# A change to a kernel

A Trainium2 kernel in raw Bass. Each change is traced through the code before it is run; then its result is given, and at the end why.

## The inputs

The reference program's inputs, by name, type and shape:

~~~text
x: float32 [4, 1024, 256]
ctx_1024: float32 [4, 64, 256]
g_xattn: float32 [1]
g_ffn: float32 [1]
L0_xattn_Wq: float32 [256, 256]
L0_xattn_Wk: float32 [256, 256]
L0_xattn_Wv: float32 [256, 256]
L0_xattn_gru_wih: float32 [768, 256]
L0_xattn_gru_whh: float32 [768, 256]
L0_xattn_gru_bih: float32 [768]
L0_xattn_gru_bhh: float32 [768]
L0_xattn_slot_norm_w: float32 [256]
L0_xattn_input_norm_w: float32 [256]
L0_ffn_gate_w: float32 [16, 256]
L0_ffn_up_w: float32 [16, 1024, 256]
L0_ffn_up_b: float32 [16, 1024]
L0_ffn_gw: float32 [16, 1024, 256]
L0_ffn_gb: float32 [16, 1024]
L0_ffn_down_w: float32 [16, 256, 1024]
L0_ffn_down_b: float32 [16, 256]
L0_ffn_sh_gate_w: float32 [512, 256]
L0_ffn_sh_up_w: float32 [512, 256]
L0_ffn_sh_down_w: float32 [256, 512]
~~~

## The kernel

This version passes the check below. Parts that the changes do not touch are left out, as marked.

~~~python
import concourse.bass as bass
from concourse import mybir
from contextlib import ExitStack
F32 = mybir.dt.float32
F32R = mybir.dt.float32r
F16 = mybir.dt.float16
I32 = mybir.dt.int32
U32 = mybir.dt.uint32
ALU = mybir.AluOpType
ACT = mybir.ActivationFunctionType
AX = mybir.AxisListType.X
P = 128
GROUP = 512
BLK = GROUP // P
# ... lines 15 to 33 left out
def flamingo_kernel(nc, x, ctx_tok, tanh_in, wq, wk_t, wv_t, wih_t, whh_t, vectors, gate_t,
                    w_expert, gate_b, up_b, down_b, w_shared, out):
    T, D = x.shape
# ... lines 37 to 39 left out
    KC = D // P
    G = T // GROUP
# ... lines 42 to 44 left out
    SCALE = float(D) ** -0.5
# ... lines 46 to 51 left out
    E = gate_t.shape[1]
# ... lines 53 to 61 left out
    ROW = D + E
# ... lines 63 to 72 left out
    with ExitStack() as whole:
# ... lines 74 to 95 left out
        O = 544
# ... lines 97 to 99 left out
        vw_hi = att("vw_hi", [P, PAIRS, 2, 3 * D], F32R)
        whh_hi = att("whh_hi", [P, KC, 3 * D], F32R)
        whh_lo = att("whh_lo", [P, KC, 3 * D], F32R)
# ... lines 103 to 106 left out
        vw_lo = att("vw_lo", [P, PAIRS, 2, 3 * D], F32R)
# ... lines 108 to 145 left out
        before = before_end("before", [P, P])
# ... lines 147 to 175 left out
        idx_out = small_place("idx_out", [P, BLK], U32)
        weight = small_place("weight", [P, BLK, 1])
# ... lines 178 to 190 left out
        got = after_attn("got", [P, BLK, ROW])
        y = after_attn("y", [P, BLK, D])
# ... lines 193 to 201 left out
        wih_sb = late_slots[0]("wih_sb", [P, KC, 3 * D])
        ctx_sb = late_slots[0]("ctx_sb", [P, M // P, D])
        whh_sb = late_slots[1]("whh_sb", [P, KC, 3 * D])
        ctx_sq = late_slots[1]("ctx_sq", [P, M // P, D])
        wk_sb = late_slots[2]("wk_sb", [P, KC, D])
        wq_sb = late_slots[2]("wq_sb", [P, KC, D])
        wv_sb = late_slots[2]("wv_sb", [P, KC, D])
# ... lines 209 to 214 left out
        vw_f = [place(f"vw_f{pair}", [P, 3 * D]) for pair, place in enumerate((gates, later_attn))]
        vw_own = [place(f"vw_own{pair}", [P, 3 * D], F32R) for pair, place in enumerate((gates, later_attn))]
# ... lines 217 to 240 left out
        b_down = Region(O + 181248, O + 197632)("b_down", [P, E, D])
        side = ps("side", [P, 2, 512])
        ssq = side[:, 0, :]
# ... lines 244 to 250 left out
        def sum_squares(pe, run, pair, g4, wait_read=None):
            pe.wait_ge(s_sq, run + 1)
# ... lines 253 to 266 left out
        W = 3 * D // 2
# ... lines 268 to 283 left out
        e_w = sem("e_w")
# ... lines 285 to 290 left out
        def x_blk(g, b):
            c0 = g * GROUP + b % 2 * D
            return x_raw[:, b // 2, c0:c0 + D]
        wide = ps("wide", [P, 4, 512])
        down = ps("down", [P, 2, 512])
        with ExitStack() as main:
            gate_banks = wide
            gate_r, gate_z, gate_h, gate_x = (gate_banks[:, i, :] for i in range(4))
            score = down
            rms_b = side[:, 1, :]
            csum_t = rms_b[:, P:P + NB]
            small = side[:, 0, :]
            logit = side[:, 1, :]
            egate, eup, edown, exps = wide[:, 0:2, :], wide[:, 2:4, :], down, side
            m_r, m_z, m_h, m_x = (sem(f"m_{n}") for n in "rzhx")
            a_r, a_z, a_h, a_n = (sem(f"a_{n}") for n in "rzhn")
            v_q = sem("v_q")
            v_pre, v_mix, v_new = (sem(f"v_{n}") for n in ("pre", "mix", "new"))
            v_ms = sem("v_ms")
            v_rms = sem("v_rms")
            v_rmsd = sem("v_rmsd")
            m_rmst = sem("m_rmst")
            v_diag = sem("v_diag")
            m_score, m_rms, m_csum = sem("m_score"), sem("m_rms"), sem("m_csum")
            a_rms = sem("a_rms")
            v_recd, m_rect, v_dia2, m_rec = (sem(n) for n in ("v_recd", "m_rect", "v_dia2", "m_rec"))
            v_mul, v_top, v_neg, a_exp, v_rden, v_rsum = (sem(n) for n in
                                                          ("v_mul", "v_top", "v_neg", "a_exp", "v_rden", "v_rsum"))
            v_rec, v_attn, a_attn, v_alo = sem("v_rec"), sem("v_attn"), sem("a_attn"), sem("v_alo")
            d_attn = [sem(f"d_attn{h}") for h in range(2)]
            d_first = sem("d_first")
            DMA_ATTN = 2 * 2 * 16
            v_sh1 = sem("v_sh1")
            n_x1 = sem("n_x1")
# ... lines 325 to 332 stand in the diff
                first = FIRST.index(g) % 2 * KC
                return wide[:, first:first + KC, :]
            def normed(g):
                if g in NORM_BY_VECTOR:
                    return n_x, NORM_BY_VECTOR.index(g) + 1
                return n_x1, NORM_BY_SCALAR.index(g) + 1
            def norm_of(g):
                return (mv0, rstd0, shift0) if g < G1 else (mv1, rstd1, shift1)
            UNITS = 2 * G
            def tokens(pair, g4):
                g = pair * GPP + g4
                return slice(g * GROUP, (g + 1) * GROUP)
            LAST = ITERS - 1
            RUN_UNITS = ITERS * UNITS
            TURN = LAST * UNITS + 2 * GPP
            rows = nc.dram_tensor("token_rows", (T, ROW), F32, kind="Internal").ap()
            ids = nc.dram_tensor("token_ids", (E, CAP), U32, kind="Internal").ap()
            idv = ids.rearrange("(q f) (a b) -> a f q b", f=BLK, b=BW)
            hrows = rows[:, 0:D].rearrange("(g b p) d -> g p b d", b=BLK, p=P)
            orows = out.rearrange("(g b p) d -> g p b d", b=BLK, p=P)
            l_w = [sem("l_w0"), sem("l_w1")]
            l_idx, p_idx, g_in_, w_y = sem("l_idx"), sem("p_idx"), sem("gathered"), sem("w_y")
            hg = work[:, 0:4, :].rearrange("p a t -> p (a t)").rearrange("p (s b d) -> p s b d", b=BLK, d=D)
            x_ring = work[:, 4:8, :].rearrange("p a t -> p (a t)").rearrange("p (s b d) -> p s b d", b=BLK, d=D)
            above = work[:, 0, :]
            tie = work[:, 1, :]
            count = work[:, 2, :]
            taken = work[:, 3, :]
            slot = work[:, 4, :]
# ... lines 362 to 366 left out
            flat_got = got[:, :, :].rearrange("p b c -> p (b c)")
# ... lines 368 to 385 left out
            v_x1, v_st, v_ln, a_norm, v_norm = (
                sem(n) for n in ("v_x1", "v_st", "v_ln", "a_norm", "v_norm"))
# ... lines 388 to 397 left out
            p_out, p_step, p_sums = sem("p_out"), sem("p_step"), sem("p_sums")
            g_add = sem("scattered")
            t_xt, a_xt, v_xt, v_wt = sem("t_xt"), sem("a_xt"), sem("v_xt"), sem("v_wt")
            a_w, v_w = sem("a_w"), sem("v_w")
            k_g, k_u, k_silu, k_hid, k_hi, k_lo, k_dn = (sem(f"k_{n}") for n in ("g", "u", "silu", "hid", "hi", "lo", "dn"))
            k_out, k_yo = sem("k_out"), sem("k_yo")
            def last_sums(j):
                return exps[:, 0, 0:D] if j == BLK - 1 else edown[:, j // 2, (j % 2) * D:(j % 2 + 1) * D]
# ... lines 406 to 411 left out
            def slot_banks(g):
                return (down, down, side, side, down, down, down, wide[:, 2:4, :])[g]
            def h_banks(g):
                return (side, side, side, side, side, down, wide[:, 0:2, :], down)[g]
# ... lines 416 to 429 left out
            def _(sp):
                def load_raw(g):
                    for k in range(KC):
                        sp.dma_start(x_raw[:, k, group_of(g)].rearrange("p (c d) -> p c d", d=D),
# ... lines 434 to 468 left out
                def load_x(g):
# ... lines 470 to 473 left out
                    else:
                        sp.wait_ge(v_x1, g - 1)
                    for k in range(KC):
                        sp.dma_start(x_part(g, k), xv[g][:, :, k * P:(k + 1) * P]).then_inc(l_x[g], 16)
                def store_x1(g):
                    sp.wait_ge(v_x1, g + 1)
# ... lines 480 to 531 left out
                srows = rows[:, D:ROW].rearrange("(g c p) e -> c p g e", c=BLK, p=P)
# ... lines 533 to 540 left out
                sp.wait_ge(g_in_, 16 * BLK)
                sp.dma_start(raw[:, HALF_F:FE, :], w_expert[0, :, HALF_F:FE, :]).then_inc(l_w[1], 16)
                sp.dma_start(b_down[:, :, :], down_b.rearrange("(a e) d -> a e d", a=1).to_broadcast([P, E, D]))\
# ... lines 544 to 547 left out
                with sp.Fori(0, E - 1) as e:
                    for h in range(2):
                        sp.wait_ge(a_w, e * FE + (h + 1) * HALF_F)
                        sp.wait_ge(v_w, e * FE + (h + 1) * HALF_F)
                        sp.dma_start(raw[:, half_slice(h), :],
                                     w_expert[bass.ds(e + 1, 1), :, half_slice(h), :].rearrange("a p f n -> p (a f) n"))\
                            .then_inc(l_w[h], 16)
            @block.gpsimd
            def _(pool):
# ... lines 557 to 593 left out
                pool.wait_ge(n_x, 2)
                for b in range(B):
                    lo = (b % 2) * MB
                    pool.wait_ge(a_whi, 1 + b)
                    nc.gpsimd.tensor_tensor(kq_lo[:, :, b, lo:lo + MB], kq_f[:, :, b * MB:(b + 1) * MB],
                                            kq_hi[:, :, b, lo:lo + MB].bitcast(F32), ALU.subtract).then_inc(p_wlo, 1)
                pool.wait_ge(l_whh, 16)
                nc.gpsimd.tensor_copy(whh_hi[:, :, :], whh_sb[:, :, :]).then_inc(p_wlo, 1)
                pool.wait_ge(p_wlo, B + 1)
                nc.gpsimd.tensor_tensor(whh_lo[:, :, :], whh_sb[:, :, :], whh_hi[:, :, :].bitcast(F32),
                                        ALU.subtract).then_inc(p_wlo, 1)
                for pair in range(PAIRS):
                    pool.wait_ge(a_own, pair + 1)
                    if pair == 1:
                        pool.wait_ge(v_dia2, 1)
                    nc.gpsimd.tensor_tensor(vw_f[pair][:, :].bitcast(F32R), vw_f[pair][:, :],
                                            vw_own[pair][:, :].bitcast(F32), ALU.subtract).then_inc(p_own, 1)
                def low_of(g, run):
                    sl = slice(g * GROUP, (g + 1) * GROUP)
                    pool.wait_ge(s_hi, run + 1)
                    nc.gpsimd.tensor_tensor(slots_lo[:, :, sl], slots[:, :, sl], slots_hi[:, :, sl].bitcast(F32),
                                            ALU.subtract).then_inc(s_lo, 1)
                for g in POOL_LOW:
                    low_of(g, g)
                pool.wait_ge(s_lo, G)
                pool.sem_inc(s_sqk, G)
                pool.sem_inc(s_sq, G)
                for it in range(ITERS - 1):
                    for g in range(G):
# ... lines 623 to 628 stand in the diff
                        low_of(g, run)
                def iota_select(dst, src, op, fill, base):
                    nc.gpsimd.affine_select(out=dst[:, :], in_=src[:, :], compare_op=op, fill=fill, base=base,
                                            pattern=[[1, P]], channel_multiplier=-1).then_inc(p2, 1)
                def shared_lo(f):
                    if f == 0:
                        pool.wait_ge(v_pre, LAST * UNITS + 2 * GPP + 3)
                    else:
                        pool.wait_ge(v_pre, LAST * UNITS + 2 * (GPP + f) + 2)
                    pool.wait_ge(t_tok, GPP + f)
                    pool.wait_ge(a_sh, f + 1)
                    nc.gpsimd.tensor_tensor(sh_lo[:, f, :], sh_full[:, f, :], sh_hi[:, f, :].bitcast(F32),
                                            ALU.subtract).then_inc(p_sh, 1)
                pool.wait_ge(m_x, TURN)
                pool.wait_ge(v_alo, 2 * PAIRS * ITERS)
                nc.gpsimd.memset(gw_hi[:, :, :].bitcast(F32), 0.0).then_inc(p2, 1)
                nc.gpsimd.memset(gw_lo[:, :, :].bitcast(F32), 0.0).then_inc(p2, 1)
                nc.gpsimd.memset(same_e[:, :], 0.0).then_inc(p2, 1)
                nc.gpsimd.memset(neg_f[:, :], 0.0).then_inc(p_neg, 1)
                for u in range(32):
                    nc.gpsimd.memset(bit_f[:, u:u + 1], float(1 << (29 - u)) if u < 30 else 0.0)
                    last = nc.gpsimd.memset(bit_i[:, u:u + 1], 1 << (28 - u) if u < 29 else 0)
                last.then_inc(p_bit, 1)
                pool.wait_ge(p_neg, 1)
                nc.gpsimd.affine_select(out=neg_f[:, :], in_=neg_f[:, :], compare_op=ALU.not_equal, fill=-1.0,
                                        base=0, pattern=[[-1, P]], channel_multiplier=1).then_inc(p_neg, 1)
                pool.wait_ge(p_neg, 2)
                nc.gpsimd.tensor_copy(neg_i[:, :], neg_f[:, :]).then_inc(p_neg, 1)
                pool.wait_ge(l_gw, 16)
# ... lines 658 to 681 left out
                pool.wait_ge(w_x1, 16 * KC * G)
                for g in range(G - 2):
                    add_y(g)
                pool.wait_ge(l_idx, 16)
                pool.wait_ge(w_score, 16 * BLK)
                for i in range(2):
                    pool.wait_ge(w_rows[i], 16 * G // 2)
                nc.gpsimd.tensor_copy(idx_in[:, :], idx_all[:, 0, :]).then_inc(p_idx, 1)
                pool.wait_ge(p_idx, 1)
                for j in range(BLK):
                    pool.indirect_dma_start(got[:, j, :], None, rows,
                                            bass.IndirectOffsetOnAxis(idx_in[:, j:j + 1], 0)).then_inc(g_in_, 16)
                add_y(G - 2)
                add_y(G - 1)
                def gather(e):
                    nc.gpsimd.tensor_copy(idx_in[:, :], idx_all[:, bass.ds(e, 1), :].rearrange("p a j -> p (a j)"))\
                        .then_inc(p_idx, 1)
                    pool.wait_ge(p_idx, e + 1)
                    pool.sem_inc(p_step, 1)
                    for j in range(BLK):
                        pool.indirect_dma_start(got[:, j, :], None, rows,
                                                bass.IndirectOffsetOnAxis(idx_in[:, j:j + 1], 0)).then_inc(g_in_, 16)
                def turn_of(e, more):
                    pool.wait_ge(g_in_, 16 * BLK * (e + 1))
                    pool.sem_inc(p_step, 1)
                    nc.gpsimd.tensor_copy(idx_out[:, :], idx_in[:, :]).then_inc(p_out, 1)
                    if more:
                        pool.wait_ge(p_out, e + 1)
                        pool.wait_ge(t_xt, e + 1)
# ... lines 711 to 724 stand in the diff
                pool.sem_inc(p_sums, 1)
                with pool.Fori(0, E - 1) as e:
                    turn_of(e, True)
                turn_of(E - 1, False)
            @block.tensor
            def _(pe):
                def gru_unit(it, pair, g4, c, between=None, parts=("first", "second", "attention"), early=None):
                    u = it * UNITS + (pair * GPP + g4) * 2 + c
                    sl = tokens(pair, g4)
                    b = g4 // 2
                    half = slice((g4 % 2) * GROUP, (g4 % 2 + 1) * GROUP)
                    if c == 0:
                        pe.wait_ge(s_hi, it * G + pair * GPP + g4 + 1)
                        pe.wait_ge(s_lo, it * G + pair * GPP + g4 + 1)
                    def from_slots(out, f, stop, ks=range(KC)):
                        n = ks[0] * 3
                        for k in ks:
                            for w, s in ((whh_hi, slots_hi), (whh_hi, slots_lo), (whh_lo, slots_hi)):
                                n += 1
                                last = nc.tensor.matmul(out[:, :], w[:, k, f * P:(f + 1) * P], s[:, k, sl],
                                                        start=(n == 1), stop=(stop and n == 3 * KC))
                        return last
                    def from_attention(out, f, start):
                        cols = slice(f * P, (f + 1) * P)
                        nc.tensor.matmul(out[:, :], vw_hi[:, pair, b, cols], attn[:, pair, b, half],
                                         start=start, stop=False)
                        return nc.tensor.matmul(out[:, :], vw_lo[:, pair, b, cols], attn[:, pair, b, half],
                                                start=False, stop=True)
                    def wait_attention():
# ... lines 754 to 791 left out
                    from_attention(gate_x, 4 + c, True).then_inc(m_x, 1)
# ... lines 793 to 810 left out
                def spread_rms(s, h):
                    if h == 0:
                        pe.wait_ge(v_diag, s + 1)
                    else:
                        pe.wait_ge(a_rms, 2 * s + 1)
                    if s == 0:
                        pe.wait_ge(a_pick, 1)
                    nc.tensor.matmul(rms_b[:, :], pick_group[:, h, :], spread[:, :, :].rearrange("p b t -> p (b t)"),
                                     start=True, stop=True).then_inc(m_rms, 1)
# ... lines 820 to 825 left out
                def turn_rec(s):
                    pe.wait_ge(v_recd, s + 1)
# ... lines 828 to 833 left out
                def half_iteration(it, pair, softmax, more):
                    s = 2 * it + pair + 1
                    turn = softmax and not more
# ... lines 837 to 843 left out
                    gru_unit(it, pair, 1, 0, (lambda: spread_rms(s, 0)) if softmax else None)
                    if softmax:
                        spread_rms(s, 1)
                    gru_unit(it, pair, 1, 1)
                    if more:
                        sum_squares(pe, first_run, pair, 0, (v_ms, s + 1))
                    if turn:
                        turn_slots(0, (v_mul, 2 * s + 2))
                    gru_unit(it, pair, 2, 0, (lambda: column_sums(s)) if softmax else None)
                    def spread_after_slots():
                        if turn:
                            pe.wait_ge(v_x1, 1)
# ... lines 856 to 858 left out
                    if more:
                        sum_squares(pe, first_run + 1, pair, 1, (v_ms, s + 1))
                    if turn:
                        turn_slots(1, (v_attn, 2 * s + 2))
                    gru_unit(it, pair, 3, 0)
                    gru_unit(it, pair, 3, 1, (lambda: turn_slots(2, (v_dia2, s + 1))) if turn else None)
                    if more:
# ... lines 866 to 886 left out
                def turn_slots(g, *free):
                    pe.wait_ge(v_new, LAST * G + g + 2)
                    for wait in free:
                        pe.wait_ge(*wait)
                    for k in range(KC):
                        last = turn_block(g, k)
                    last.then_inc(t_tok, 1)
                pe.wait_ge(c_pool, C_IDENT)
                pe.wait_ge(l_ctx, 16)
                for t in range(M // P):
                    for k in range(KC):
                        last = nc.tensor.transpose(small_banks[0][:, k * M + t * P:k * M + (t + 1) * P],
                                                   ctx_sb[:, t, k * P:(k + 1) * P], ident[:, :])
                last.then_inc(t_pn, 1)
                def project(bank, w, x_):
                    for j in range(KC):
                        for k in range(KC):
                            last = nc.tensor.matmul(bank[:, j * M:(j + 1) * M], w[:, k, j * P:(j + 1) * P],
                                                    x_[:, k, :], start=(k == 0), stop=(k == KC - 1))
                    last.then_inc(m_w, 1)
                def value_weights(n):
                    for k in range(KC):
                        last = nc.tensor.matmul(small_banks[vw_bank[n]][:, 0:W], vp_t[:, k, (n // 2) * P:(n // 2 + 1) * P],
                                                wih_sb[:, k, (n % 2) * W:(n % 2 + 1) * W],
                                                start=(k == 0), stop=(k == KC - 1))
                    last.then_inc(m_w, 1)
                pe.wait_ge(w_pn, 1)
                pe.wait_ge(l_wk, 16)
                project(small_banks[1], wk_sb, pn_t)
                pe.wait_ge(l_wv, 16)
                project(small_banks[2], wv_sb, pn_t)
                pe.wait_ge(e_w, 1)
                pe.wait_ge(l_wq, 16)
                project(small_banks[0], wq_sb, kp_t)
                turn_first(0)
                turn_first(2)
# ... lines 923 to 948 stand in the diff
                gru_unit(0, 0, 0, 1, lambda: turn_first(4))
                turn_rms(1)
                turn_first(5)
                gru_unit(0, 0, 1, 0, lambda: turn_first(6))
                spread_rms(1, 0)
                turn_first(7)
                gru_unit(0, 0, 1, 1, lambda: spread_rms(1, 1))
                pe.wait_ge(s_s0, G)
                scores(1, 1, (G - 1, G))
                sum_squares(pe, G, 0, 0, (v_ms, 2))
                gru_unit(0, 0, 2, 0)
                gru_unit(0, 0, 2, 1)
                sum_squares(pe, G + 1, 0, 1, (v_ms, 2))
                gru_unit(0, 0, 3, 0, lambda: column_sums(1))
                gru_unit(0, 0, 3, 1, lambda: spread_rec(1), early=lambda: turn_rec(1))
                sum_squares(pe, G + 2, 0, 2, (v_ms, 2))
                half_iteration(0, 1, True, True)
                half_iteration(1, 0, True, True)
                half_iteration(1, 1, True, True)
                half_iteration(ITERS - 1, 0, True, False)
                def turn_h(g, *free):
                    if g < G - 1:
                        pe.wait_ge(a_norm, g + 1)
                    else:
                        pe.wait_ge(v_norm, 1)
                    for wait in free:
                        pe.wait_ge(*wait)
                    for b in range(BLK):
                        for k in range(KC):
# ... lines 978 to 992 left out
                def into_hidden(n, g, f, between=None):
                    sl = bass.ds(g * GROUP, GROUP)
# ... lines 995 to 1006 left out
                def out_of_hidden(n, g, f):
                    pe.wait_ge(v_lo, n + 1)
                    if f == 0:
                        pe.wait_ge(a_y, g + 1)
                    for b in range(BLK):
                        tok = slice(b * P, (b + 1) * P)
                        for m, (h, w) in enumerate(((hid_hi, sh_hi), (hid_lo, sh_hi), (hid_hi, sh_lo))):
                            last = nc.tensor.matmul(down[:, b // 2, (b % 2) * D:(b % 2 + 1) * D], h[:, f, tok],
                                                    w[:, f, 4 * P:6 * P], start=(f == 0 and m == 0 and b % 2 == 0),
                                                    stop=(f == FS - 1 and m == 2), skip_group_check=True)
                    last.then_inc(m_dn, 1)
                def body(g, f, between=None):
                    n = g * FS + f
                    into_hidden(n + LAG, g + (f + LAG) // FS, (f + LAG) % FS, between)
                    out_of_hidden(n, g, f)
                def counting_body(g, f):
                    u = (g * FS + f) * 2 + LAG
                    body(g, f, lambda: count_product(u))
                    count_product(u + 1)
                def count_product(u):
                    pe.wait_ge(v_cnt, u + 1)
                    count_mm().then_inc(m_cnt, 1)
                pe.sem_inc(m_dn, FS)
                pe.sem_inc(k_dn, FE)
                def subtract_hi(g):
                    pe.wait_ge(a_hh, g + 1)
                    for k in range(KC):
                        last = nc.tensor.matmul(h_banks(g)[:, k, :], neg_i[:, :], slots_hi[:, k, group_of(g)],
                                                start=False, stop=True, skip_group_check=True)
                    last.then_inc(m_sub, 1)
                gru_unit(LAST, 1, 0, 0)
                gru_unit(LAST, 1, 0, 1, lambda: turn_slots(3, (v_x1, 3)))
                gru_unit(LAST, 1, 1, 0)
# ... lines 1040 to 1052 stand in the diff
                turn_slots(6, (v_x1, 6))
                turn_h(4, (a_hlo, 4))
                gru_unit(LAST, 1, 3, 1, lambda: subtract_hi(4))
                turn_h(5, (v_x1, 7))
                pe.wait_ge(p_gw, 2)
                pe.wait_ge(a_hlo, 5)
                router(0)
                turn_h(6, (a_r, RUN_UNITS + 1), (a_z, RUN_UNITS + 1))
                router(1)
                subtract_hi(5)
                pe.wait_ge(v_half, 1)
                pe.wait_ge(a_h, RUN_UNITS + 1)
                turn_block(G - 1, 0).then_inc(t_tok, 1)
                subtract_hi(6)
                pe.wait_ge(v_new, LAST * G + G + 1)
                pe.wait_ge(v_pre, RUN_UNITS + 1)
                turn_block(G - 1, 1).then_inc(t_tok, 1)
                for g in range(2, 7):
                    router(g)
                pe.wait_ge(p_sh, FS)
                turn_h(7, (a_hlo, 6))
                into_hidden(0, 0, 0)
                router(7).then_inc(m_log, 1)
                pe.wait_ge(p2, 3 + 2 * G + 6)
                into_hidden(1, 0, 1, lambda: count_product(0))
                for c in range(BLK):
                    last = nc.tensor.transpose(logit[:, c * P:(c + 1) * P], sg[:, c * P:(c + 1) * P], ident[:, :])
                last.then_inc(t_score, 1)
                count_product(1)
                with pe.Fori(0, G_BIS) as g:
# ... lines 1083 to 1118 left out
                def turn_rows(e):
                    pe.wait_ge(g_in_, 16 * BLK * (e + 1))
                    for k in range(KC):
                        for j in range(BLK):
                            last = nc.tensor.transpose(exps[:, k, j * P:(j + 1) * P], got[:, j, k * P:(k + 1) * P],
                                                       ident[:, :])
                    last.then_inc(t_xt, 1)
# ... lines 1126 to 1138 left out
                def out_of_expert(e, f):
                    n = e * FE + f
                    pe.wait_ge(k_lo, n + 1)
                    if f == 0:
                        pe.wait_ge(a_y, G + 1)
                        pe.wait_ge(k_out, BLK * e + 1)
                    for j in range(BLK):
                        tok = slice(j * P, (j + 1) * P)
                        for m, (h, w) in enumerate(((hid_hi, w_hi), (hid_lo, w_hi), (hid_hi, w_lo))):
                            last = nc.tensor.matmul(edown[:, j // 2, (j % 2) * D:(j % 2 + 1) * D], h[:, f % RING, tok],
# ... lines 1149 to 1151 left out
                def expert(e, more):
# ... lines 1153 to 1158 left out
                    if more:
# ... lines 1160 to 1180 left out
                def out_of_last(e, m, blocks=range(2)):
# ... lines 1182 to 1184 left out
                    if m == 0:
                        pe.wait_ge(k_out, BLK * e + 1)
# ... lines 1187 to 1216 left out
            def _(act):
# ... lines 1218 to 1241 left out
                def copy_rms(s, h, first=False):
                    act.wait_ge(m_rms, 2 * s + h + 1)
                    if not first:
                        act.wait_ge(d_attn[h], DMA_ATTN * s)
                    nc.scalar.activation(rms_c[:, h, :], rms_b[:, :], ACT.Copy).then_inc(a_rms, 1)
                def exponentials(s):
                    act.wait_ge(v_neg, s + 1)
                    nc.scalar.activation(expo[:, :], expo[:, :], ACT.Exp, bias=neg_top[:, :],
                                         scale=ctx_rstd[:, s % 2:s % 2 + 1], accum_out=den[:, :]).then_inc(a_exp, 1)
# ... lines 1251 to 1254 left out
                def half_iteration(it, pair, softmax, more=True):
                    s = 2 * it + pair + 1
                    def high(g4):
                        return (lambda: slots_high(it, pair, g4),) if more else ()
# ... lines 1259 to 1266 left out
                    if softmax:
                        gru_unit(it, pair, 1, 0, lambda: copy_rms(s, 0), high(0), (lambda: copy_rms(s, 1),))
                        gru_unit(it, pair, 1, 1, None, (lambda: exponentials(s),))
# ... lines 1270 to 1274 left out
                    to_sigmoid = () if more else (lambda: nc.scalar.preload_act_table(ACT.Sigmoid),)
# ... lines 1276 to 1297 left out
                def value_weights(n):
                    act.wait_ge(m_w, 4 + n)
                    nc.scalar.activation(vw_f[n // 2][:, (n % 2) * W:(n % 2 + 1) * W], small_banks[vw_bank[n]][:, 0:W],
                                         ACT.Copy, scale=ctx_rstd[:, n // 2:n // 2 + 1]).then_inc(e_w, 1)
                def own_weights(pair):
                    act.wait_ge(e_w, 5 + 2 * pair)
# ... lines 1304 to 1314 left out
                act.wait_ge(t_pn, 1)
                act.wait_ge(l_vec, 16)
                for k in range(KC):
                    last = nc.scalar.activation(pn_t[:, k, :], small_banks[0][:, k * M:(k + 1) * M], ACT.Copy,
                                                scale=vecs[:, 14 + k:15 + k])
                last.then_inc(w_pn, 1)
                act.wait_ge(m_w, 1)
                nc.scalar.activation(kp_t[:, :, :], small_banks[1], ACT.Copy).then_inc(e_w, 1)
                act.wait_ge(m_w, 2)
                nc.scalar.activation(vp_t[:, :, :], small_banks[2], ACT.Copy).then_inc(e_w, 1)
                act.wait_ge(c_pool, C_PICK)
                for r in (0, LOW):
                    last = nc.scalar.activation(pick_group[r:r + NB, :, :], pick_f[:, :, :], ACT.Copy)
                last.then_inc(a_pick, 1)
                normalise(1)
                act.wait_ge(m_w, 3)
                act.wait_ge(v_vec, 1)
                for k in range(KC):
                    last = nc.scalar.activation(kq_f[:, k, :], small_banks[0][:, k * M:(k + 1) * M], ACT.Copy,
                                                scale=scaled_w[:, k:k + 1])
                last.then_inc(e_w, 1)
                act.wait_ge(e_w, 3)
                act.wait_ge(c_pool, C_KQ)
                for b in range(B):
                    lo = (b % 2) * MB
                    nc.scalar.activation(kq_hi[:, :, b, lo:lo + MB], kq_f[:, :, b * MB:(b + 1) * MB],
                                         ACT.Copy).then_inc(a_whi, 1)
                normalise(3, range(0, 2))
                first_high(0)
# ... lines 1344 to 1358 stand in the diff
                attention_hi(0, 0)
                attention_hi(0, 1)
                act.wait_ge(v_alo, 1)
                for b in range(2):
                    act.dma_start(attn[rows_of(1 - b), 0, b, 0:GROUP].bitcast(F32), expo[rows_of(b), 0:GROUP])\
                        .then_inc(d_attn[0] if b else d_first, 16)
                act.wait_ge(v_bias, 1)
                gru_unit(0, 0, 0, 0, None, (), (lambda: normalise(6),))
                gru_unit(0, 0, 0, 1, None, (lambda: first_slots(5),), (lambda: normalise(7),))
                gru_unit(0, 0, 1, 0, lambda: first_slots(6), (lambda: copy_rms(1, 0), lambda: first_slots(7)))
                gru_unit(0, 0, 1, 1, None, (lambda: copy_rms(1, 1), new_high))
                gru_unit(0, 0, 2, 0, None, (lambda: slots_high(0, 0, 1),))
                gru_unit(0, 0, 2, 1, lambda: exponentials(1))
                gru_unit(0, 0, 3, 0, None, (lambda: slots_high(0, 0, 2),))
                gru_unit(0, 0, 3, 1, None, (lambda: attention_hi(1, 0), lambda: attention_hi(1, 1)))
                half_iteration(0, 1, True)
                half_iteration(1, 0, True)
                half_iteration(1, 1, True)
                half_iteration(ITERS - 1, 0, True, more=False)
                def shared_hi(f):
                    act.wait_ge(l_sh, 16)
                    nc.scalar.activation(sh_hi[:, f, :], sh_full[:, f, :], ACT.Copy).then_inc(a_sh, 1)
                def normalise_x1(g):
                    act.wait_ge(v_ln, CHAIN_OF[g] + 1)
                    if g >= 2:
                        act.wait_ge(w_rows[g % 2], 16 * (g // 2))
                        act.wait_ge(t_h, g - 1)
                    elif g == 0:
                        for moved in d_attn:
# ... lines 1388 to 1407 left out
                def scale_sums(g):
# ... lines 1409 to 1411 left out
                    nc.scalar.activation(y[:, :, :].rearrange("p b d -> p (b d)"),
                                         down[:, :, :].rearrange("p a c -> p (a c)"), ACT.Copy,
# ... lines 1414 to 1460 left out
                def rows_hi(e):
                    act.wait_ge(t_xt, e + 1)
                    nc.scalar.activation(xt_hi[:, :, :], exps[:, :, :], ACT.Copy).then_inc(a_xt, 1)
                def expert(e, more):
                    for f in range(FE):
# ... lines 1466 to 1468 left out
                        nc.scalar.activation(silu[:, f % 2, :], egate[:, f % 2, :], ACT.Silu,
                                             bias=b_gate[:, bass.ds(e, 1), f:f + 1].rearrange("p a b -> p (a b)"))\
# ... lines 1471 to 1473 left out
                        elif more:
# ... lines 1475 to 1478 left out
                    if more:
# ... lines 1480 to 1500 left out
            def _(dve):
                def gru_group(it, pair, g4, first=(), second=()):
                    g = it * G + pair * GPP + g4
                    sl = tokens(pair, g4)
                    for c, between in enumerate((first, second)):
# ... lines 1506 to 1512 left out
                        nc.vector.tensor_tensor(pre[:, :], pre[:, :], gate_x[:, :], ALU.add).then_inc(v_pre, 1)
# ... lines 1514 to 1524 left out
                def token_rms(s, pair):
                    dve.wait_ge(s_ss, GPP * (s + 1))
                    cols = slice(pair * GPP * BLK, (pair + 1) * GPP * BLK)
                    nc.vector.tensor_scalar(ms[:, :], ssq[:, cols], 1.0 / D, RMS_EPS, ALU.mult,
# ... lines 1529 to 1551 left out
                def scale_scores(s, h, first=False):
# ... lines 1553 to 1555 left out
                    dve.wait_ge(a_rms, 2 * s + h + 1)
# ... lines 1557 to 1571 left out
                def csum_reciprocal(s):
# ... lines 1573 to 1577 left out
                    two_parts(rec_parts, rec, v_rec, 3 * (s + 1), v_recd)
# ... lines 1579 to 1598 left out
                def add_x(g, parts=range(KC)):
# ... lines 1600 to 1606 left out
                    if k == KC - 1:
                        last.then_inc(v_x1, 1)
                def statistics(g):
                    dve.wait_ge(v_x1, g + 1)
# ... lines 1611 to 1702 left out
                st.add(nc.vector.tensor_scalar(var0[:, 2 * NT:], csum[:, :], 1.0 / D, RMS_EPS, ALU.mult, ALU.add))
# ... lines 1704 to 1772 left out
                def last_gates(g4, c, *between):
# ... lines 1774 to 1780 left out
                    nc.vector.tensor_tensor(pre[:, :], pre[:, :], gate_x[:, :], ALU.add).then_inc(v_pre, 1)
# ... lines 1782 to 1794 left out
                dve.sem_inc(k_out, 1)
# ... lines 1796 to 1836 left out
                def bisect_keep(u):
                    dve.wait_ge(m_cnt, u + 1)
                    nc.vector.tensor_scalar(keep[:, :], small[:, 0:1], float(CAP), bit_f[:, bass.ds(u, 1)], ALU.is_lt,
                                            ALU.mult).then_inc(v_bis, 1)
                    dve.wait_ge(v_bis, 2 * u + 1)
                    nc.vector.scalar_tensor_tensor(cand[:, :], keep[:, :], bit_i[:, bass.ds(u, 1)], cand[:, :],
# ... lines 1843 to 1854 left out
                def counting_body(i, f, more=True):
# ... lines 1856 to 1861 left out
                    if more:
# ... lines 1863 to 1971 left out
                def take_scores(e, first=False):
                    if not first:
                        dve.wait_ge(k_yo, e)
                    nc.vector.tensor_scalar(weight[:, :, :], got[:, :, bass.ds(D + e, 1)], tanh_g[:, 1:2], None,
                                            ALU.mult).then_inc(v_wt, 1)
                def results(e):
                    def add_bias(j):
                        nc.vector.tensor_tensor(y[:, j, :], edown[:, j // 2, (j % 2) * D:(j % 2 + 1) * D],
                                                b_down[:, bass.ds(e, 1), :].rearrange("p a d -> p (a d)"),
                                                ALU.add).then_inc(k_out, 1)
                    def scale(j):
                        return nc.vector.tensor_scalar(y[:, j, :], y[:, j, :], weight[:, j, :], None, ALU.mult)
                    dve.wait_ge(k_dn, (e + 2) * FE)
                    dve.wait_ge(p_sums, e + 1)
                    dve.wait_ge(v_wt, e + 1)
# ... lines 1987 to 1989 left out
                    dve.wait_ge(k_out, BLK * (e + 1) + 1)
# ... lines 1991 to 1993 left out
                def expert(e, more):
                    for f in range(FE):
                        n = e * FE + f
                        dve.wait_ge(k_u, n + 1)
                        dve.wait_ge(k_silu, n + 3)
                        dve.wait_ge(k_hi, n + 1)
                        nc.vector.scalar_tensor_tensor(
                            hid[:, f % 2, :], eup[:, f % 2, :], b_up[:, bass.ds(e, 1), f:f + 1].rearrange("p a b -> p (a b)"),
                            silu[:, f % 2, :], ALU.add, ALU.mult).then_inc(k_hid, 1)
                        if f < FE - AHEAD:
                            split(e, f + AHEAD)
                        elif more:
                            split(e + 1, f - (FE - AHEAD))
                        dve.wait_ge(k_hi, n + 3)
                        nc.vector.tensor_tensor(hid_lo[:, f % RING, :], hid[:, f % 2, :],
                                                hid_hi[:, f % RING, :].bitcast(F32), ALU.subtract).then_inc(k_lo, 1)
                    if more:
                        rows_lo(e + 1)
                    results(e)
                    take_scores(e + 1)
                rows_lo(0)
                for f in range(HALF_F, AHEAD):
                    split(0, f)
                take_scores(0, first=True)
                dve.wait_ge(l_b, 32)
                with dve.Fori(0, E - 1) as e:
                    expert(e, True)
                def last_bias(j):
                    if j == 0:
# ... lines 2023 to 2030 stand in the diff
                    nc.vector.scalar_tensor_tensor(y[:, j, :], last_sums(j), weight[:, j, :], y[:, j, :], ALU.mult, ALU.add).then_inc(k_yo, 1)
                e = E - 1
                for m in range(2 * FE):
                    f, n = m % FE, e * FE + m
                    dve.wait_ge(k_u, n + 1)
                    dve.wait_ge(k_silu, n + 3)
                    dve.wait_ge(k_hi, n + 1)
                    nc.vector.scalar_tensor_tensor(hid[:, f % 2, 0:2 * P], eup[:, f % 2, 0:2 * P], b_up[:, e, f:f + 1],
                                                   silu[:, f % 2, 0:2 * P], ALU.add, ALU.mult).then_inc(k_hid, 1)
                    if m < FE - AHEAD:
                        split(e, f + AHEAD)
                    dve.wait_ge(k_hi, n + 3)
                    nc.vector.tensor_tensor(hid_lo[:, f % RING, 0:2 * P], hid[:, f % 2, 0:2 * P],
                                            hid_hi[:, f % RING, 0:2 * P].bitcast(F32), ALU.subtract).then_inc(k_lo, 1)
                    if FE - BLK <= m < FE:
                        last_bias(m - (FE - BLK))
                    if m == FE + LAG:
                        last_results(0, (E + 1) * FE)
                        last_results(1, (E + 1) * FE)
                last_results(2, (E + 2) * FE)
                last_results(3, (E + 2) * FE + LAG)
def _columns(v):
    import numpy as _np
    return _np.ascontiguousarray(_np.swapaxes(v.reshape(v.shape[:-1] + (-1, P)), -1, -2))
def _ffn_layout(gate, up, down):
    import numpy as _np
    f, d = gate.shape
    blocks, chunks = f // P, d // P
    into = [w.T.reshape(chunks, P, blocks, P)[k] for w in (gate, up) for k in range(chunks)]
    return _np.concatenate(into + [down.T.reshape(blocks, P, d).transpose(1, 0, 2)], axis=-1)
# ... lines 2061 to 2100 left out
~~~

## The check

Each version is built for the chip and then run in the instruction-level simulator with its race detector on. The run must end, and the outputs must be finite and agree with the reference within bounds. A version can fail by a data race, a semaphore race, a deadlock, NaN or inf, wrong values, a read of memory that it has not written, or a refusal by the build. The simulator fills memory that was never written with NaN and refuses most reads of bytes that still belong to an earlier tile. The race detector takes semaphore waits and drains, with what follows from them, as order. Queue order serves between TensorE's matmuls and transposes, except in the row-tile case below; on another engine it does not order a compute instruction's write after an earlier compute instruction's read, whatever the distance. It also counts as data races, when nothing orders them, two engines on one PSUM bank and 32-partition quadrant, reads included; two matmuls from different row tiles of one tiling mode into one bank and quadrant; and two Pool instructions in which different Q7 cores both read or both write the same 16 partitions, the cores being counted from each operand's start partition. A wait on an engine's compute instruction covers its earlier compute instructions. Most reads of SBUF or PSUM bytes last written under another tensor's name are refused, padding included.

## Change 1, to the kernel above

~~~diff
--- before.py
+++ after.py
@@ -325,8 +325,8 @@
             a_pick = sem("a_pick")
             v_bias = sem("v_bias")
             POOL_LOW = ()
-            small_banks = (side[:, 1, :], down[:, 0, :], down[:, 1, :], side[:, 0, :])
-            vw_bank = (1, 2, 3, 0)
+            small_banks = (side[:, 1, :], down[:, 0, :], down[:, 1, :], side[:, 0, :], gate_x)
+            vw_bank = (1, 3, 3, 4)
             def turn_banks(g):
                 if g >= G1:
                     return down[:, :, :]
@@ -623,6 +623,8 @@
                         run = it * G + g + G
                         pool.wait_ge(v_new, it * G + g + 2)
                         pool.wait_ge(s_ss, run - 1)
+                        if run == G + 2:
+                            pool.wait_ge(v_recd, 2)
                         multiply(g)
                         pool.wait_ge(s_sqk, run + 1)
                         add_squares(pool, g)
@@ -711,14 +713,25 @@
                         pool.wait_ge(v_wt, e + 1)
                         pool.sem_inc(p_step, 1)
                         gather(e + 1)
+                    if not more:
+                        pool.wait_ge(t_xt, e + 1)
+                        pool.wait_ge(v_wt, e + 1)
+                        pool.wait_ge(p_out, e + 1)
+                        for j in range(BLK):
+                            pool.indirect_dma_start(got[:, j, 0:D], None, out,
+                                                    bass.IndirectOffsetOnAxis(idx_out[:, j:j + 1], 0)).then_inc(g_in_, 16)
                     pool.wait_ge(k_yo, e + 1)
                     pool.wait_ge(p_out, e + 1)
                     pool.sem_inc(p_step, 1)
                     for j in range(BLK):
                         if not more and j > 0:
                             pool.wait_ge(k_yo, e + 1 + j)
-                        pool.indirect_dma_start(out, bass.IndirectOffsetOnAxis(idx_out[:, j:j + 1], 0), y[:, j, :],
-                                                None, compute_op=ALU.add).then_inc(g_add, 16)
+                        if more:
+                            pool.indirect_dma_start(out, bass.IndirectOffsetOnAxis(idx_out[:, j:j + 1], 0), y[:, j, :],
+                                                    None, compute_op=ALU.add).then_inc(g_add, 16)
+                        else:
+                            pool.indirect_dma_start(out, bass.IndirectOffsetOnAxis(idx_out[:, j:j + 1], 0), y[:, j, :],
+                                                    None).then_inc(g_add, 16)
                     pool.wait_ge(g_add, 16 * BLK * (e + 1))
                     pool.sem_inc(p_sums, 1)
                 pool.wait_ge(w_y, 16 * G)
@@ -923,26 +936,25 @@
                 pe.wait_ge(l_wih, 16)
                 pe.wait_ge(e_w, 2)
                 value_weights(0)
-                value_weights(1)
                 pe.wait_ge(e_w, 3)
                 turn_rms(0)
                 turn_first(1)
                 turn_first(3)
                 spread_rms(0, 0)
-                value_weights(2)
-                spread_rms(0, 1)
+                value_weights(1)
                 pe.wait_ge(a_whi, B)
                 pe.wait_ge(p_wlo, B)
-                pe.wait_ge(e_w, 5)
+                pe.wait_ge(e_w, 4)
                 scores(0, 0, (2, 4), True, (0,))
+                spread_rms(0, 1)
                 scores(0, 0, (2, 4), True, (1,))
-                pe.wait_ge(a_rms, 2)
-                value_weights(3)
                 pe.sem_inc(s_ss, G)
                 pe.wait_ge(p_wlo, B + 2)
                 gru_unit(0, 0, 0, 0, None, ("first",))
-                pe.wait_ge(e_w, 7)
+                pe.wait_ge(e_w, 5)
+                value_weights(2)
                 column_sums(0)
+                value_weights(3)
                 turn_rec(0)
                 spread_rec(0)
                 gru_unit(0, 0, 0, 0, None, ("second", "attention"))
@@ -1040,13 +1052,13 @@
                 turn_h(0, (v_x1, 4))
                 pe.wait_ge(p_neg, 3)
                 def turn_and_subtract():
+                    subtract_hi(0)
                     turn_slots(4, (v_x1, 2))
-                    subtract_hi(0)
                 gru_unit(LAST, 1, 1, 1, turn_and_subtract)
                 turn_h(1, (a_hlo, 1))
                 gru_unit(LAST, 1, 2, 0, lambda: subtract_hi(1))
+                turn_slots(5, (v_x1, 5))
                 turn_h(2, (a_hlo, 2))
-                turn_slots(5, (v_x1, 5))
                 gru_unit(LAST, 1, 2, 1, lambda: subtract_hi(2))
                 turn_h(3, (a_hlo, 3))
                 gru_unit(LAST, 1, 3, 0, lambda: subtract_hi(3))
@@ -1344,15 +1356,15 @@
                 first_high(2)
                 normalise(3, range(2, BLK))
                 value_weights(0)
-                value_weights(1)
-                copy_rms(0, 0, True)
                 first_high(1)
                 first_high(3)
+                copy_rms(0, 0, True)
                 copy_rms(0, 1, True)
+                value_weights(1)
                 own_weights(0)
+                exponentials(0)
                 value_weights(2)
                 value_weights(3)
-                exponentials(0)
                 own_weights(1)
                 act.wait_ge(l_g, 16)
                 nc.scalar.activation(tanh_g[:, :], g_in[:, :], ACT.Tanh).then_inc(c_act, 1)
@@ -2023,8 +2035,9 @@
                         dve.wait_ge(p_sums, E)
                         dve.wait_ge(v_wt, E)
                         dve.wait_ge(l_bd, 16)
-                    nc.vector.tensor_scalar(y[:, j, :], b_down[:, E - 1, :], weight[:, j, :], None, ALU.mult)\
-                        .then_inc(k_out, 1)
+                        dve.wait_ge(g_in_, 16 * BLK * (E + 1))
+                    nc.vector.scalar_tensor_tensor(y[:, j, :], b_down[:, E - 1, :], weight[:, j, :], got[:, j, 0:D],
+                                                   ALU.mult, ALU.add).then_inc(k_out, 1)
                 def last_results(j, done):
                     dve.wait_ge(k_dn, done)
                     dve.wait_ge(k_out, BLK * (E - 1) + 2 + j)
~~~

### Trace

1. Hunks in order.
 - `small_banks` gains `gate_x` (`wide[:, 3, :]`), and `vw_bank` becomes (1, 3, 3, 4): products go to down 0, side 0, side 0, wide 3.
 - Pool waits for `v_recd` 2 at run G+2.
 - The last `turn_of` gathers `out` rows into `got[:, j, 0:D]` on `g_in_`, then scatters without `compute_op`.
 - The PE prologue moves `value_weights(1..3)` and `spread_rms(0, 1)`. The waits on `e_w` become 4 and 5; `e_w` 7 and `a_rms` 2 go.
 - The PE tail swaps `subtract_hi(0)` with `turn_slots(4)`, and `turn_slots(5)` with `turn_h(2)`.
 - ACT moves `copy_rms(0, 0)`, `value_weights(1)` and `exponentials(0)`.
 - DVE `last_bias` waits for `g_in_` 16·BLK·(E+1) and adds `got`.

2. Names and counts. `gate_x` is unpacked from `wide` before `small_banks`, so index 4 exists. Three `project` calls take `m_w` to 3 and product n takes it to 4+n, which is ACT's `act.wait_ge(m_w, 4 + n)`. The kp, vp and kq copies take `e_w` to 3, and the products take it to 4, 5, 6, 7 in both queues' new order.

3. Down banks. Does `scores(0, 0, ...)` overwrite an unread product? `score = down`, and only product 0 lies there. `pe.wait_ge(e_w, 4)` is met by the ACT copy of product 0. Product 1 no longer uses down 1, so value 4 suffices.

4. Side 0. Product 1 is issued after `spread_rms(0, 0)`, where the passing code put product 2 in the same bank; `v_diag` 1 stands before it. Product 2 reuses the bank. Its PE instruction follows `pe.wait_ge(e_w, 5)`, which is ACT's completed read of product 1. The Trainium skill's PSUM page makes a collision a matter of bank and quadrant, and this pair is ordered there.

5. Side 1. The wait on `a_rms` 2 protected product 3 in that bank. `column_sums(0)` now writes `csum_t` in side 1. ACT issues `copy_rms(0, 1, True)` before `value_weights(1)`, and a wait on an ACT compute instruction covers its earlier compute instructions, so `e_w` 5 closes the removal. `spread_rms(0, 1)` still waits for `a_rms` 1.

6. Wide 3. Product 3 writes `gate_x`, in which `turn_first` output may lie. ACT's `first_high(1)` and `first_high(3)` precede `e_w` 5. DVE's reads of those banks are left out; `column_sums(0)` precedes product 3 in the PE queue, but its waits are also left out. The score products of `scores(0, 0, (2, 4), ...)` need the slot parts, which suggests those reads are already past; this is not shown by a line. The "first" part of the unit runs earlier, and the only printed matmul into `gate_x` is in the attention part.

7. Is product 3 read before attention overwrites `gate_x`, given no `e_w` 7? ACT reads product 3 in `value_weights(3)`, then runs `own_weights(1)`, then `attention_hi(0, 0)`. Attention matmuls read `attn`, which the later ACT and DMA work produces. `wait_attention` is left out, but any wait for that data lies after the read in ACT order. Product 2 in side 0 is similar for `sum_squares(pe, G, ...)`. Whether `turn_rec(0)` or `spread_rec(0)` writes side 0 before that is in left-out lines; `turn_slots(2, (v_dia2, s + 1))` with slot bank `side` shows only that one of the side banks is used. This stays a residual risk.

8. Prologue deadlock. ACT passes products 0's copy, highs 1 and 3, and copies rms half 0 (`m_rms` 1). PE needs `e_w` 4, scores half 0, then `a_rms` 1 for spread half 1. ACT then takes `m_rms` 2, copies product 1 (`m_w` 5, already issued), runs `own_weights(0)` at `e_w` 5, and waits for `v_neg` 1. PE scores half 1 does not need the exponentials. PE products 2 and 3 need `e_w` 5 and what `column_sums(0)` waits for; ACT's exponentials come before its copies of 2 and 3, so no cycle is visible.

9. Pool's wait. `run == G + 2` is it 0, g 2. `v_recd` 2 comes from `csum_reciprocal(1)`, after `column_sums(1)` in unit (0, 0, 3, 0). PE before that needs squares of runs G and G+1 only, and `sum_squares(pe, G + 2, ...)` comes after unit (3, 1). Pool has finished run G+1 by then. No cycle.

10. PE tail. `subtract_hi(0)` accumulates in side (`h_banks(0)`) and `turn_slots(4)` writes down, freed by `v_x1` 2. `turn_slots(5)` writes down, freed by `v_x1` 5; `turn_h(2)` writes side, with `a_hlo` 2. Banks differ in each swapped pair. Could `a_hh` 1 need `t_tok` 5, or `v_x1` 5 need `t_h` 3? `turn_h(0)` has only `v_x1` 4 before it, and group 0's split follows from group 0's transpose. ACT and DVE orders here are left out, so a cycle through queue order is unproven either way.

11. Last gather, overwriting `got`. PE's transposes read columns 0:D; `pool.wait_ge(t_xt, e + 1)` with e = E−1 is their completion. `take_scores(E-1)` gives `v_wt` E. `idx_out` is copied from `idx_in`, completed by `p_out` E. Earlier scatters have read their indices: `g_add` 16·BLK·(E−1) was awaited.

12. Contents of `out`. `w_y` 16·G precedes the loop, and each expert's adds are awaited on `g_add`. The DMA page warns that queues do not order dependent DMAs; these completion waits do. Each gather reads [P, D] rows of `out`. Four gathers raise `g_in_` from 16·BLK·E to 16·BLK·(E+1), exactly the DVE wait. PE's last wait at 16·BLK·E comes before `t_xt` E, hence before any new increment. `got` columns 0:D are all written before DVE reads.

13. The plain scatter. DVE forms bias·weight + old row, then `last_results` adds sums·weight, so writing y replaces old + new. Indices within one expert are distinct tokens under the top-CAP selection, and the gather/scatter indices are the same `idx_out`. Scatter j follows its `k_yo`, which follows DVE's `g_in_` wait for all four gathers. No read of `out` can meet the scatter.

14. Operand legality. `scalar_tensor_tensor` takes `b_down[:, E - 1, :]`, scalar `weight[:, j, :]` and `got[:, j, 0:D]`, all F32 in SBUF, partition 0, the two tensors of shape [P, D] and the scalar [P, 1]. `y` was released by `p_sums` E. Pool waits for `k_yo` only after issuing the gathers, so DVE's new wait cannot cycle.

15. Weighing. No printed line gives a fault. The riskiest new access is the gather over `got`, closed by `pool.wait_ge(t_xt, e + 1)` together with `v_wt`. The leftover doubt is an unordered bank use after the dropped `e_w` 7, then a cycle in the tail. The forecast is a pass.

Verdict before the run: it passes the check (chance of passing: 73 in 100).

### Result

The version passed the check.

## Why change 1 passed

A near version failed with a data race:

~~~text
PsumBankConflict: PSUM bank conflict (core 0): PE WRITE(side) and the earlier Activation READ(side) both use PSUM bank 1, partitions 0-31, and nothing orders them: the earlier instruction is Activation instruction #16 and engine PE is only synchronized with Activation instructions through #8.
Prior Instruction I-4679 : ACT Activation out=[dt.float32@kq_f_157_set+256:[[512, 128], [1, 256]]] in=[dt.float32@side_set+768:[[1024, 128], [1, 256]], 0, dt.float32@scaled_w_164_set+1:[[2, 128], [1, 1]], 0] func=ActivationFunctionType.Copy  update:S[e_w]++1
[cut]
~~~

From that version to this one:

~~~diff
--- before.py
+++ after.py
@@ -937,9 +937,9 @@
                 pe.wait_ge(e_w, 2)
                 value_weights(0)
+                pe.wait_ge(e_w, 3)
                 turn_rms(0)
                 turn_first(1)
                 turn_first(3)
                 spread_rms(0, 0)
-                pe.wait_ge(e_w, 3)
                 value_weights(1)
                 pe.wait_ge(a_whi, B)
~~~

The most fragile place is bank `side[:, 1, :]` in the PE prologue. It is both `small_banks[0]`, where `project(small_banks[0], wq_sb, kp_t)` leaves the product that ACT copies into `kq_f`, and `rms_b`, which `spread_rms(0, 0)` writes.

The copy is `kq_f[:, k, :]` from `small_banks[0][:, k * M:(k + 1) * M]`; its last instruction raises `e_w` to 3. In this version `pe.wait_ge(e_w, 3)` stands before `turn_rms(0)`, so every later PE write to `side` follows that read. The wait also stood there before the change.

The near version put it after `spread_rms(0, 0)`. Its message names ACT #16, the read at `side_set+768`, which is `side[:, 1, 256:512]` and so k = 1, with `update:S[e_w]++1`. PE was ordered only through ACT #8. The PE instruction is cut off; it is likely in `turn_rms(0)` or `spread_rms(0, 0)`. The `a_pick` wait in `spread_rms` covers only ACT work before the `kq_f` copy.

The rule is in the check and in the Trainium skill's PSUM page: two engines on one bank and quadrant must be ordered, reads included.

Of the other reuses, the printed lines close these: product 0 in `down` by `e_w` 4, the first rms copy by `a_rms` 1, product 1 in side 0 and the second rms copy by `e_w` 5. Those of wide 3, and of side 0 after product 2, rest on left-out lines. The late gather holds by `t_xt`, `v_wt` and `g_in_`.

The trace in hindsight. The forecast was right. Steps 4 and 5 carried most of it, closing the reuse of both side banks by `e_w` 5. The exact risk, the `kq_f` read before the first rms write, was not tested; step 2 only counted `e_w` to 3.

Step 10 is false in "has only `v_x1` 4 before it": `turn_h` also runs `pe.wait_ge(a_norm, g + 1)`, so `a_norm` 1 for group 0.

Steps 6, 7 and 10 rested on left-out waits; step 13 took distinct indices from a selection not printed. For the simulator, the pass settles the doubts on wide 3, on the dropped `e_w` 7 and on a cycle in the tail. A chip run is not run.

To carry over. When a PE prologue is reordered and its PSUM banks are reused, list for each bank the last read by another engine and check that a PE wait covers that read before PE's next write there, such as one on the read's own increment or on a later compute instruction of that engine, including for waits the diff leaves as context.
